# A change to a kernel

A Trainium2 kernel in raw Bass. Each change is traced through the code before it is run; then its result is given, and at the end why.

## The inputs

From the reference program:

~~~python
kernel_name = 'mk_perceiver_d1_seqx_r4_5e67eb'
~~~

The reference program's inputs, by name, type and shape:

~~~text
x: float32 [1, 128, 256]
ctx_1024: float32 [1, 12544, 256]
L0_xattn_Wq: float32 [256, 1024]
L0_xattn_Wk: float32 [256, 1024]
L0_xattn_Wv: float32 [256, 1024]
L0_xattn_Wo: float32 [1024, 256]
L0_attn_W_qkv: float32 [768, 256]
L0_attn_proj: float32 [16, 16, 128]
L0_attn_W_out: float32 [256, 256]
L0_attn_b_out: float32 [256]
L0_ffn_gate_w: float32 [16, 256]
L0_ffn_w1: float32 [16, 256, 1024]
L0_ffn_w2: float32 [16, 1024, 256]
~~~

## The kernel

This version passes the check below. Parts that the changes do not touch are left out, as marked.

~~~python
from contextlib import ExitStack
import concourse.bass as bass
from concourse import mybir
ALU = mybir.AluOpType
ACT = mybir.ActivationFunctionType
AX_X = mybir.AxisListType.X
F32 = mybir.dt.float32
F32R = mybir.dt.float32r
F16 = mybir.dt.float16
I32 = mybir.dt.int32
RMAX = bass.bass_isa.ReduceOp.max
P = 128
D = 256
KH = D // P
H = 16
DH = 64
INNER = H * DH
HP = H // 2
HD = D // H
F = 128
BANK = 512
GH = BANK // P
NG = H // GH
CT = 7
PAIRS = (CT + 1) // 2
STEPS = CT * 4
RING = 2 * CT
LESS = 12
EXP = 13
LOW = 14
WEIGH = 16
TURN = 8
MAX = 9
DIAG = 11
ROW = 11
SUM = 24
PR = 7
VW = DH + 2
AH = 7
VS = HD + 2
NE = 16
FF = 1024
FT = FF // P
CAP = 10
CS = 32
QE = P // CS
NQ = NE // QE
LOG_PSCALE = 11 * 0.6931471805599453
SCALE = DH ** -0.5
EPS = 1e-5
GELU_A = 0.7978845608028654
GELU_B = 0.044715
UNITS = 8
def perceiver_layer(nc, x, ctx_in, Wq, Wk, Wv, Wo, W_qkv, proj, W_out, b_out, gate_w, w1, w2, out):
    R = ctx_in.shape[1]
    NT = R // P
    NC = NT // CT
    assert R % (P * CT) == 0 and NC % 2 == 0 and NT % 2 == 0 and x.shape[1] == P
    assert CAP == max(int(1.25 * P / NE) + int(1.25 * P / NE) % 2, 4)
    with ExitStack() as ctx:
        def sb(name, shape, dt=F32):
            return ctx.enter_context(nc.sbuf_tensor(name, shape, dt))
        def sem(name):
            return ctx.enter_context(nc.semaphore(name))
        bank = [ctx.enter_context(nc.psum_tensor(f"pair{i}", [P, 2, BANK], F32)) for i in range(4)]
        def bk(i, n=BANK):
            return bank[i // 2][:, i % 2, 0:n]
        ident = sb("ident", [P, P])
        upper = sb("upper", [P, P])
        ones = sb("ones", [P, P])
        ones_r = sb("ones_r", [P, P], F32R)
        iota_i = sb("iota_i", [P, CS], I32)
        iota_f = sb("iota_f", [P, CS])
# ... lines 74 to 84 left out
        Oacc = sb("Oacc", [P, H, VW])
# ... lines 86 to 88 left out
        def part(n, at=None):
            at = place[0] if at is None else at
            place[0] = at + n
            return pool_[:, at:at + n]
# ... lines 93 to 97 left out
        raw = part(CT * D).rearrange("p (j k) -> p j k", j=CT)
# ... lines 99 to 106 left out
        Wv_sb = part(KH * INNER).rearrange("p (k n) -> p k n", k=KH)
        Vf = Vall[:, :].bitcast(F32)
        Pf = Pall[:, :].bitcast(F32)
        scan = [Vf[:, b * CT * D:(b + 1) * CT * D] for b in range(2)]
        squares = [Vf[:, b * CT * D:(b + 1) * CT * D] for b in range(2, 4)]
        Wo_sb = sb("Wo_sb", [P, HP, D])
        WqkvT = sb("WqkvT", [P, KH, 3 * D])
        WoutT = sb("WoutT", [P, KH, D])
# ... lines 115 to 124 left out
        blkmax = sb("blkmax", [P, H])
        fall = sb("fall", [P, H])
        alpha = sb("alpha", [P, H])
        chsq = sb("chsq", [P, 2])
        amax = sb("amax", [P, 4])
        gmax = sb("gmax", [P, 4])
        sigma = sb("sigma", [P, 4])
        lnp = sb("lnp", [P, 1])
        den = sb("den", [P, 2 * H])
        O = Vf[:, 0:INNER]
        OT = Vf[:, INNER:2 * INNER].rearrange("p (j l) -> p j l", j=HP)
        va = sb("va", [P, H, VS])
        free = 2 * INNER
        qkT = Vf[:, free + 4096:free + 4096 + 4 * P].rearrange("p (j l) -> p j l", j=4)
        kv = Vf[:, free + 4608:free + 4608 + H * VS].rearrange("p (h d) -> p h d", h=H)
        qp = Vf[:, free:free + 1024], Vf[:, free + 1024:free + 2048]
        kp = Vf[:, free + 2048:free + 3072], Vf[:, free + 3072:free + 4096]
        fneg = Pf[:, 0:BANK], Pf[:, BANK:2 * BANK]
        fexp = Pf[:, 2 * BANK:3 * BANK], Pf[:, 3 * BANK:4 * BANK]
        lg = sb("lg", [P, 8, NE])
        small = sb("small", [P, 8])
        oh = sb("oh", [P, CS])
        of = Oacc[:, :, :].rearrange("p h d -> p (h d)")
        comb = of[:, 0:NE * CS]
        disp = of[:, NE * CS:2 * NE * CS]
# ... lines 150 to 178 left out
        A_ready = sem("A_ready")
        wvhi_ready = sem("wvhi_ready")
        wv_ready = sem("wv_ready")
        scan_loaded = [sem(f"scan_loaded{b}") for b in range(2)]
        raw_loaded = sem("raw_loaded")
        sq_done = sem("sq_done")
        sq_merged = sem("sq_merged")
        tr_ready = sem("tr_ready")
        ctxhi_ready = sem("ctxhi_ready")
        ctxlo_ready = sem("ctxlo_ready")
# ... lines 189 to 200 left out
        shrunk = sem("shrunk")
# ... lines 202 to 204 left out
        gmax_ready = sem("gmax_ready")
        sig_ready = sem("sig_ready")
        vone_ready = sem("vone_ready")
        v_ready = sem("v_ready")
        vhi_ready = sem("vhi_ready")
        vlo_ready = sem("vlo_ready")
# ... lines 211 to 214 left out
        pv_done = sem("pv_done")
# ... lines 216 to 256 left out
        ctx_chunks = ctx_in.rearrange("a (c j p) k -> (a c) p j k", j=CT, p=P)
# ... lines 258 to 261 left out
        T_LAST = NG * NT
        def skip_first(eng, semaphore, count):
            if not isinstance(count, int) or count > 0:
                eng.wait_ge(semaphore, count)
        def acc_of(h):
            return bk(3 + h // GH % 2)[:, h % GH * (DH + 1):(h % GH + 1) * (DH + 1)]
        def tiles_of(p):
            return min(2, CT - 2 * p)
        def pair_at(i, k, lag, first, ahead):
            for p in range(PAIRS):
                t = STEPS - CT + 1 + 3 * p + lag
                if k == t and ahead:
                    return i + 1, p
                if k == t - STEPS and not first:
                    return i, p
            return None
        def values_at(n):
            return bk((2, 7)[n % 2])
        def late(i, k, lag, first, last):
            b = k - lag
            if (first and b < 0) or (last and b >= 0):
                return None
            return i * STEPS + b, b % STEPS
        def late_unit(i, k, lag, first, last):
            b = k - lag
            if b % CT or (first and b < 0) or (last and b >= 0):
                return None
            return i * NG + b // CT, b // CT % NG
        block = ctx.enter_context(nc.Block())
        @block.sync
        def _(sp):
            sp.dma_start(x_sb[:, :], x2d).then_inc(s_x, 16)
            sp.dma_start(Wk_sb, Wk.rearrange("(k p) n -> p k n", p=P)).then_inc(s_wk, 16)
            sp.dma_start(Wq_sb, Wq.rearrange("(k p) n -> p k n", p=P)).then_inc(s_wq, 16)
            sp.dma_start(Wv_sb, Wv.rearrange("(k p) n -> p k n", p=P)).then_inc(s_wv, 16)
            sp.dma_start(raw, ctx_chunks[0]).then_inc(raw_loaded, 16)
            for b in range(2):
                sp.dma_start(scan[b].rearrange("p (j k) -> p j k", j=CT), ctx_chunks[b]).then_inc(scan_loaded[b], 16)
            with sp.Fori(0, NC // 2 - 1) as i:
                for b in range(2):
                    sp.wait_ge(sq_done, i * 2 + (b + 1))
                    sp.dma_start(scan[b].rearrange("p (j k) -> p j k", j=CT), ctx_chunks[i * 2 + (b + 2)]
                                 ).then_inc(scan_loaded[b], 16)
            with sp.Fori(0, NC - 1) as i:
                sp.wait_ge(tr_ready, i * PAIRS + PAIRS)
                sp.dma_start(raw, ctx_chunks[i + 1]).then_inc(raw_loaded, 16)
            def load_unit(n):
                w, e = units[n]
                dst = unit[n % UNITS][:, :]
                if w is w1:
                    dst, src = dst.rearrange("p (k f) -> p k f", k=KH), w[e].rearrange("(k p) f -> p k f", p=P)
                else:
                    dst, src = dst.rearrange("p (t d) -> p t d", t=FT), w[e].rearrange("(t p) d -> p t d", p=P)
                sp.dma_start(dst, src).then_inc(unit_loaded[n % UNITS], 16)
            sp.wait_ge(p_ready, T_LAST)
            for n in range(UNITS):
                load_unit(n)
            for n in range(UNITS, len(units)):
                sp.wait_ge(unit_used, n - UNITS + 1)
                load_unit(n)
            sp.wait_ge(res_ready, 1)
            sp.dma_start(out2d, res).then_inc(stored, 16)
            sp.wait_ge(stored, 16)
        @block.gpsimd
        def _(pool):
            pool.memset(ident[:, :], 0.0).then_inc(pool_own, 1)
            pool.memset(ones[:, :], 1.0).then_inc(pool_own, 1)
            pool.memset(bd[:, :, :], 0.0).then_inc(bd_zero, 1)
            pool.wait_ge(pool_own, 2)
            pool.affine_select(out=ident[:, :], in_=ident[:, :], compare_op=ALU.not_equal, fill=1.0,
                               base=0, pattern=[[-1, P]], channel_multiplier=1).then_inc(ids, 1)
            pool.affine_select(out=upper[:, :], in_=ones[:, :], compare_op=ALU.is_ge, fill=0.0,
                               base=0, pattern=[[1, P]], channel_multiplier=-1).then_inc(ids, 1)
            pool.iota(iota_i[:, :], pattern=[[1, CS]], base=0, channel_multiplier=0).then_inc(ids, 1)
            pool.memset(Oacc[:, :, :], 0.0).then_inc(ids, 1)
            pool.memset(lnp[:, :], LOG_PSCALE).then_inc(ids, 1)
            pool.memset(amax[:, 0:1], 0.0).then_inc(sq_merged, 1)
            pool.memset(va[:, :, :], 1.0).then_inc(vone_ready, 1)
            with pool.Fori(0, NC // 2) as i:
                for b in range(2):
                    pool.wait_ge(sq_done, i * 2 + (b + 1))
                    pool.wait_ge(sq_merged, i * 2 + (b + 1))
                    pool.tensor_tensor(amax[:, 0:1], amax[:, 0:1], chsq[:, b:b + 1], ALU.add).then_inc(sq_merged, 1)
            pool.memset(V_hi[:, :, :, DH:DH + 1], 1.0).then_inc(vone_ready, 1)
            pool.wait_ge(wmax_ready, 1)
            pool.wait_ge(sq_merged, NC + 1)
            pool.partition_all_reduce(gmax[:, 0:2], amax[:, 0:2], P, RMAX).then_inc(gmax_ready, 1)
            def block_(i, first=False):
                for g in range(NG):
                    u = i * NG + g
                    hs4 = slice(g * GH, (g + 1) * GH)
                    pool.wait_ge(mnew_ready, u + 1)
                    pool.tensor_tensor(fall[:, hs4], mold[:, hs4], mnew[:, hs4].bitcast(F32), ALU.subtract
                                       ).then_inc(fall_ready, 1)
                    pool.wait_ge(alpha_ready, u + 1)
                    if not first:
                        pool.wait_ge(summed, u + (1 - NG))
                    pool.tensor_tensor(mold[:, hs4], mnew[:, hs4].bitcast(F32), ones[:, 0:GH], ALU.mult
                                       ).then_inc(mold_ready, 1)
                    for n in range(GH):
                        h = g * GH + n
                        ins = pool.tensor_scalar(Oacc[:, h, 0:DH + 1], Oacc[:, h, 0:DH + 1], alpha[:, h:h + 1],
                                                 None, ALU.mult)
                    ins.then_inc(shrunk, 1)
            block_(0, first=True)
            with pool.Fori(1, NC) as i:
                block_(i)
        @block.scalar
        def _(act):
            for r in range(6):
                act.dma_start(Wqkv_sb[r], W_qkv[r * P:(r + 1) * P, :]).then_inc(s_tail, 16)
# ... lines 373 to 381 left out
            def root(n):
                act.wait_ge(var_ready, n + 1)
                nc.scalar.activation(vstd[:, 1:2], vstd[:, 0:1], ACT.Sqrt).then_inc(std_ready, 1)
# ... lines 385 to 391 left out
            def split_hi(i, p, first):
                n = tiles_of(p)
                if not first:
                    act.wait_ge(s_ready, i * STEPS + (2 * p + n - CT))
                    act.wait_ge(v_ready, i * RING + (2 * p + n - CT))
                act.wait_ge(tr_ready, i * PAIRS + (p + 1))
                nc.scalar.copy(ctxT[:, 2 * p:2 * p + n, 0, :, :].rearrange("p j k r -> p j (k r)"),
                               bk(5, n * D).rearrange("p (j n) -> p j n", j=n)).then_inc(ctxhi_ready, 1)
            def square(c, b, n):
                act.wait_ge(scan_loaded[b], 16 * n)
                if not isinstance(c, int):
                    act.wait_ge(sq_merged, c)
                nc.scalar.activation(squares[b], scan[b], ACT.Square, accum_out=chsq[:, b:b + 1]
                                     ).then_inc(sq_done, 1)
            for b in range(2):
                square(b, b, 1)
            with act.Fori(1, NC // 2) as i:
                for b in range(2):
                    square(i * 2 + b, b, i + 1)
            act.wait_ge(wT_ps, 1)
            for n in range(3):
                nc.scalar.copy(WqkvT[:, :, :].rearrange("p k n -> p (k n)")[:, n * BANK:(n + 1) * BANK],
                               bk(4 + n)).then_inc(wT_ready, 1)
            nc.scalar.copy(WoutT[:, :, :].rearrange("p k n -> p (k n)"), bk(7)).then_inc(wT_ready, 1)
            act.wait_ge(wT_ps, 2)
            nc.scalar.copy(gateT[:, :, :].rearrange("p k n -> p (k n)"), bk(4, KH * NE)).then_inc(wT_ready, 1)
            for p in range(PAIRS):
                split_hi(0, p, True)
            act.wait_ge(gmax_ready, 1)
            nc.scalar.activation(sigma[:, 1:2], gmax[:, 0:1], ACT.Sqrt).then_inc(sig_ready, 1)
            act.wait_ge(sig_ready, 2)
            act.wait_ge(vone_ready, 2)
            act.wait_ge(ids, 5)
            act.wait_ge(wv_ready, 1)
            act.wait_ge(A_ready, 2 * NG)
            def block_(i, first=False, ahead=True, last=False):
                for k in range(STEPS if not last else EXP):
                    pair = None if last else pair_at(i, k, 1, first, ahead)
                    if pair:
                        split_hi(*pair, False)
                    if not last:
                        if not first or k >= RING:
                            act.wait_ge(d_ready, i * STEPS + (k + 1 - RING))
                        act.wait_ge(s_ready, i * STEPS + (k + 1))
                        nc.scalar.copy(ring[:, k % RING, :], bk(k % 2)).then_inc(copied, 1)
                        if k % 2 == 0:
                            half, j = k // RING, k % RING // 2
                            if not first:
                                act.wait_ge(pv_done, i * STEPS + ((CT, 3 * CT)[half] + j + 1 - STEPS))
                            act.wait_ge(v_ready, i * RING + (k // 2 + 1))
                            nc.scalar.activation(V_hi[:, j, half * 8:half * 8 + 8, 0:DH],
                                                 values_at(k // 2).rearrange("p (h d) -> p h d", d=DH),
                                                 ACT.Copy, scale=sigma[:, 0:1]).then_inc(vhi_ready, 1)
                    u = late_unit(i, k, ROW, first, last)
                    if u:
                        act.wait_ge(mrow_ps, u[0] + 1)
                        nc.scalar.copy(mrow[u[1] % 2], bk(6)).then_inc(mrow_ready, 1)
                        act.wait_ge(fall_ready, u[0] + 1)
                        hs4 = slice(u[1] * GH, (u[1] + 1) * GH)
                        nc.scalar.activation(alpha[:, hs4], fall[:, hs4], ACT.Exp, scale=SCALE).then_inc(alpha_ready, 1)
                    s = late(i, k, EXP, first, last)
                    if s:
                        if not (first and s[1] < PR):
                            act.wait_ge(pv_done, s[0] + (1 - PR))
                        act.wait_ge(d_ready, s[0] + 1)
                        nc.scalar.activation(P_hi[:, s[1] % PR, :], dbuf[s[1] % 2], ACT.Exp,
                                             bias=lnp[:, 0:1], scale=SCALE).then_inc(act_own, 1)
                        if not (first and s[1] < 2):
                            act.wait_ge(p_ready, s[0] - 1)
                        nc.scalar.activation(pfull[s[1] % 2], dbuf[s[1] % 2], ACT.Exp,
                                             bias=lnp[:, 0:1], scale=SCALE).then_inc(exp_done, 1)
# ... lines 463 to 485 left out
            def hidden(q):
                hp = bank[q % 2][:, :, :].rearrange("p a n -> p (a n)")
                act.wait_ge(unit_used, up_done[q])
                skip_first(act, g_ready, q)
                nc.scalar.mul(hs, hp, 0.5).then_inc(hcopy_ready, 1)
                nc.scalar.activation(hg, hp, ACT.Square).then_inc(hcopy_ready, 1)
                act.wait_ge(u_ready, q + 1)
                nc.scalar.activation(hg, hh, ACT.Tanh, scale=2 * GELU_A).then_inc(tanh_ready, 1)
            def hidden_T(q):
                act.wait_ge(hT_ps, q + 1)
                if q > 0:
                    act.wait_ge(unit_used, down_done[q - 1])
                nc.scalar.copy(hT.rearrange("p t n -> p (t n)"), bank[2][:, :, :].rearrange("p a n -> p (a n)")
                               ).then_inc(hT_ready, 1)
# ... lines 500 to 503 left out
        def _(dve_):
            steps = [0]
            def link(ins):
                steps[0] += 1
                ins.then_inc(dve, 1)
                dve_.wait_ge(dve, steps[0])
            v = nc.vector
            def layer_norm(n):
                link(v.bn_stats(st[:, :], x_sb[:, :]))
                link(v.bn_aggr(mv[:, :], st[:, :]))
                v.tensor_scalar(vstd[:, 0:1], mv[:, 1:2], EPS, None, ALU.add).then_inc(var_ready, 1)
                dve_.wait_ge(std_ready, n + 1)
                link(v.reciprocal(vstd[:, 0:1], vstd[:, 1:2]))
                v.tensor_scalar(xn[:, :], x_sb[:, :], mv[:, 0:1], vstd[:, 0:1], ALU.subtract, ALU.mult
                                ).then_inc(xn_ready, 1)
            def take_xnT(n, i):
                dve_.wait_ge(xnT_ps, n + 1)
                v.tensor_copy(xnT[:, :, :].rearrange("p k l -> p (k l)"), bk(i, D)).then_inc(xnT_ready, 1)
# ... lines 522 to 536 left out
            def split_lo(i, p):
                n = tiles_of(p)
                dve_.wait_ge(ctxhi_ready, i * PAIRS + (p + 1))
                hi, lo = [ctxT[:, 2 * p:2 * p + n, s, :, :].rearrange("p j k r -> p j (k r)") for s in range(2)]
                v.tensor_tensor(lo, bk(5, n * D).rearrange("p (j n) -> p j n", j=n), hi.bitcast(F32),
                                ALU.subtract).then_inc(ctxlo_ready, 1)
            dve_.wait_ge(s_wv, 16)
            link(v.tensor_copy(Wv_hi[:, :, :], Wv_sb))
            v.tensor_tensor(Wv_lo[:, :, :], Wv_sb, Wv_hi[:, :, :].bitcast(F32), ALU.subtract).then_inc(wv_ready, 1)
            v.tensor_reduce(amax[:, 1:2], Wv_sb.rearrange("p k n -> p (k n)"), AX_X, ALU.max,
                            apply_absolute_value=True).then_inc(wmax_ready, 1)
            for p in range(PAIRS):
                split_lo(0, p)
            dve_.wait_ge(sig_ready, 1)
            link(v.tensor_tensor(sigma[:, 2:3], sigma[:, 1:2], gmax[:, 1:2], ALU.mult))
            link(v.tensor_scalar(sigma[:, 2:3], sigma[:, 2:3], 1e-30, None, ALU.max))
            link(v.reciprocal(sigma[:, 3:4], sigma[:, 2:3]))
            link(v.tensor_scalar(sigma[:, 3:4], sigma[:, 3:4], 2048.0, None, ALU.mult))
            v.tensor_scalar(sigma[:, 0:1].bitcast(I32), sigma[:, 3:4].bitcast(I32), 0x7F800000, None,
                            ALU.bitwise_and).then_inc(sig_ready, 1)
            dve_.wait_ge(sig_ready, 2)
            def block_(i, first=False, ahead=True, last=False):
                for k in range(STEPS if not last else SUM - CT + 1):
                    pair = None if last else pair_at(i, k, 1, first, ahead)
                    if pair:
                        split_lo(*pair)
                    u = late_unit(i, k, MAX, first, last)
                    if u:
                        hs4 = slice(u[1] * GH, (u[1] + 1) * GH)
                        dve_.wait_ge(turned, u[0] + 1)
                        v.tensor_reduce(blkmax[:, hs4], bk(6).rearrange("p (h r) -> p h r", r=P), AX_X, ALU.max
                                        ).then_inc(blkmax_ready, 1)
                        dve_.wait_ge(blkmax_ready, u[0] + 1)
                        dve_.wait_ge(mold_ready, u[0] + 1)
                        v.tensor_tensor(mnew[:, hs4], mold[:, hs4], blkmax[:, hs4], ALU.max).then_inc(mnew_ready, 1)
                        dve_.wait_ge(mnew_ready, u[0] + 1)
                        if not (first and u[1] < 1):
                            dve_.wait_ge(mrow_ps, u[0])
                        v.tensor_tensor(diag[:, :, :], ident[:, :].unsqueeze(1).broadcast_to([P, GH, P]),
                                        mnew[:, hs4].bitcast(F32).unsqueeze(2).broadcast_to([P, GH, P]), ALU.mult
                                        ).then_inc(diag_ready, 1)
                    s = late(i, k, LESS, first, last)
                    if s:
                        if not (first and s[1] < 2):
                            dve_.wait_ge(exp_done, s[0] - 1)
                        if s[1] % CT == 0:
                            dve_.wait_ge(mrow_ready, i * NG + ((k - LESS) // CT + 1))
                        v.tensor_tensor(dbuf[s[1] % 2], ring[:, s[1] % RING, :], mrow[s[1] // CT % 2], ALU.subtract
                                        ).then_inc(d_ready, 1)
                    g, j = k // CT, k % CT
                    if not last:
                        dve_.wait_ge(copied, i * STEPS + (k + 1))
                        if j:
                            if j == 1:
                                if not (first and g < 2):
                                    dve_.wait_ge(turned, i * NG + (g - 1))
                            else:
                                dve_.wait_ge(topped, i * (NG * (CT - 1)) + (g * (CT - 1) + j - 1))
                            v.tensor_tensor(tops[g % 2], ring[:, (k - 1) % RING, :] if j == 1 else tops[g % 2],
                                            ring[:, k % RING, :], ALU.max).then_inc(topped, 1)
                        if k % 2 == 0:
                            half, jj = k // RING, k % RING // 2
                            dve_.wait_ge(vhi_ready, i * RING + (k // 2 + 1))
                            v.scalar_tensor_tensor(V_lo[:, jj, half * 8:half * 8 + 8, 0:DH],
                                                   values_at(k // 2).rearrange("p (h d) -> p h d", d=DH), sigma[:, 0:1],
                                                   V_hi[:, jj, half * 8:half * 8 + 8, 0:DH], ALU.mult, ALU.subtract
                                                   ).then_inc(vlo_ready, 1)
                    s = late(i, k, LOW, first, last)
                    if s:
                        dve_.wait_ge(exp_done, s[0] + 1)
                        v.tensor_tensor(P_lo[:, s[1] % PR, :], pfull[s[1] % 2], P_hi[:, s[1] % PR, :], ALU.subtract
                                        ).then_inc(p_ready, 1)
                    u = late_unit(i, k, SUM, first, last)
                    if u:
                        dve_.wait_ge(pv_done, u[0] * CT + CT)
                        dve_.wait_ge(shrunk, u[0] + 1)
                        of_unit = Oacc[:, u[1] * GH:(u[1] + 1) * GH, 0:DH + 1]
                        v.tensor_tensor(of_unit, of_unit,
                                        bk(3 + u[1] % 2, GH * (DH + 1)).rearrange("p (h d) -> p h d", h=GH),
                                        ALU.add).then_inc(summed, 1)
            block_(0, first=True)
            with dve_.Fori(1, NC - 1) as i:
                block_(i)
            block_(NC - 1, ahead=False)
            block_(NC, last=True)
            dve_.wait_ge(summed, NC * NG)
            link(v.tensor_scalar(den[:, 0:H], Oacc[:, :, DH], sigma[:, 0:1], None, ALU.mult))
            link(v.reciprocal(den[:, H:2 * H], den[:, 0:H]))
            for n in range(2):
                hs8 = slice(n * 8, n * 8 + 8)
# ... lines 627 to 631 left out
            layer_norm(1)
            take_xnT(1, 3)
            dve_.wait_ge(qkv_ps, 2)
            v.tensor_copy(va[:, :, 0:HD], bk(5, D).rearrange("p (h d) -> p h d", d=HD)).then_inc(qkv_ready, 1)
            def negative(n):
                skip_first(dve_, fexp_ready, n - 1)
                dve_.wait_ge(feat_ps, n + 1)
                v.tensor_scalar(fneg[n % 2], bk(n), 0.0, None, ALU.min).then_inc(neg_ready, 1)
            def feature(n):
                dst = (kp, qp)[n // 4][n % 4 // 2][:, n % 2 * BANK:(n % 2 + 1) * BANK]
                dve_.wait_ge(fexp_ready, n + 1)
                v.scalar_tensor_tensor(dst, bk(n), 0.0, fexp[n % 2], ALU.max, ALU.add).then_inc(feat_ready, 1)
# ... lines 644 to 676 left out
            link(v.scalar_tensor_tensor(lg[:, 5, :], bk(6, NE), -1.0, lg[:, 4, :], ALU.add, ALU.mult))
            link(v.tensor_reduce(small[:, 5:6], lg[:, 5, :], AX_X, ALU.add))
            link(v.tensor_tensor(lg[:, 6, :], lg[:, 4, :], lg[:, 1, :], ALU.mult))
            link(v.tensor_scalar(oh[:, :], iota_f[:, :], small[:, 5:6], None, ALU.is_equal))
            link(v.tensor_tensor(comb.rearrange("p (e c) -> p e c", c=CS),
                                 lg[:, 6, :].unsqueeze(2).broadcast_to([P, NE, CS]),
                                 oh[:, :].unsqueeze(1).broadcast_to([P, NE, CS]), ALU.mult))
            v.tensor_scalar(disp, comb, 0.0, None, ALU.is_gt).then_inc(comb_ready, 1)
            def gelu(q):
                dve_.wait_ge(hcopy_ready, 2 * q + 2)
                link(v.tensor_scalar(hg, hg, GELU_B, 1.0, ALU.mult, ALU.add))
                skip_first(dve_, hT_ps, q)
                v.tensor_tensor(hh, hg, hs, ALU.mult).then_inc(u_ready, 1)
                dve_.wait_ge(tanh_ready, q + 1)
                v.scalar_tensor_tensor(hh, hg, 1.0, hs, ALU.add, ALU.mult).then_inc(g_ready, 1)
            def take_y(q):
                skip_first(dve_, y_summed, q)
                dve_.wait_ge(unit_used, down_done[q])
                v.tensor_copy(y, bk(6, D)).then_inc(y_ready, 1)
# ... lines 696 to 701 left out
        def _(pe):
            def mm(out_, lhsT, rhs, start=True, stop=True):
                return pe.matmul(out_, lhsT, rhs, start=start, stop=stop, skip_group_check=True)
# ... lines 705 to 712 left out
            def transpose_tokens(n, i):
                pe.wait_ge(xn_ready, n + 1)
                for k in range(KH):
                    ins = pe.transpose(bk(i)[:, k * P:(k + 1) * P], xn[:, k * P:(k + 1) * P], ident[:, :])
                ins.then_inc(xnT_ps, 1)
                pe.wait_ge(xnT_ready, n + 1)
# ... lines 719 to 728 left out
            for r in (0, DH):
# ... lines 730 to 738 left out
                if not r:
                    ins.then_inc(A_even, 1)
            pe.wait_ge(A_ready, 2 * NG)
            def turn(i, p):
                pe.wait_ge(raw_loaded, i * 16 + 16)
                if not (isinstance(i, int) and i + p == 0):
                    pe.wait_ge(ctxlo_ready, i * PAIRS + p)
                for j in range(tiles_of(p)):
                    for k in range(KH):
                        ins = pe.transpose(bk(5)[:, (j * KH + k) * P:(j * KH + k + 1) * P],
                                           raw[:, 2 * p + j, k * P:(k + 1) * P], ident[:, :])
                ins.then_inc(tr_ready, 1)
            pe.wait_ge(s_tail, 16 * (11 + H))
            for k in range(KH):
                for r in range(6):
                    n = k * 6 + r
# ... lines 755 to 762 left out
                ins = pe.transpose(bk(4)[:, k * NE:(k + 1) * NE], gate_sb[:, k * P:(k + 1) * P], ident[0:NE, 0:NE])
            ins.then_inc(wT_ps, 1)
            pe.wait_ge(wT_ready, 5)
            for p in range(PAIRS):
                turn(0, p)
            pe.wait_ge(wv_ready, 1)
            PARTS = ((0, 0), (0, 1), (1, 0))
            def values(i, n):
                if not (isinstance(i, int) and i == 0 and n < 2):
                    pe.wait_ge(vlo_ready, i * RING + (n - 1))
                half, j = n // CT, n % CT
                for m, (s, w) in enumerate(PARTS):
                    for k in range(KH):
                        ins = mm(values_at(n), ctxT[:, j, s, k, :], (Wv_hi, Wv_lo)[w][:, k, half * BANK:(half + 1) * BANK],
                                 m + k == 0, m + k == 3)
                ins.then_inc(v_ready, 1)
            def scores(i, k, first):
                g, j = k // CT, k % CT
                if g == 0:
                    pe.wait_ge(ctxlo_ready, i * PAIRS + (j // 2 + 1))
                if not (first and k < 2):
                    pe.wait_ge(copied, i * STEPS + (k - 1))
                for m, (s, w) in enumerate(PARTS):
                    for h in range(KH):
                        ins = mm(bk(k % 2), ctxT[:, j, s, h, :], (A_hi, A_lo)[w][:, h, g * BANK:(g + 1) * BANK],
                                 m + h == 0, m + h == 3)
                ins.then_inc(s_ready, 1)
            def weigh(i, b, first):
# ... lines 791 to 797 left out
                for n in range(GH):
# ... lines 799 to 802 left out
                    ins = mm(acc_of(h), lo, V_hi[:, j, h, 0:DH + 1], False, False)
                ins.then_inc(pv_done, 1)
            def block_(i, first=False, ahead=True, last=False):
                for k in range(STEPS if not last else WEIGH + 2):
                    if not last:
                        pair = pair_at(i, k, 0, first, ahead)
                        if pair:
                            turn(*pair)
                        scores(i, k, first)
                    u = late_unit(i, k, DIAG, first, last)
                    if u:
                        pe.wait_ge(blkmax_ready, u[0] + 1)
                        pe.wait_ge(diag_ready, u[0] + 1)
                        mm(bk(6), ones_r[:, :], diag[:, :, :].rearrange("p h l -> p (h l)")).then_inc(mrow_ps, 1)
                    if not last:
                        if k % 2 == 0:
                            values(i, k // 2)
                    if k % 2:
                        for b in (k - WEIGH - 1, k - WEIGH):
                            if not (first and b < 0) and not (last and b >= 0):
                                weigh(i, b, first)
                    u = late_unit(i, k, TURN, first, last)
                    if u:
                        pe.wait_ge(topped, u[0] * (CT - 1) + (CT - 1))
                        if not (first and u[1] < 1):
                            pe.wait_ge(mrow_ready, u[0])
                        for n in range(GH):
                            ins = pe.transpose(bk(6)[:, n * P:(n + 1) * P], tops[u[1] % 2][:, n * P:(n + 1) * P], ident[:, :])
                        ins.then_inc(turned, 1)
# ... lines 832 to 897 left out
            def next_unit():
                n = done[0]
                done[0] += 1
                pe.wait_ge(unit_loaded[n % UNITS], 16 * (n // UNITS + 1))
                return unit[n % UNITS][:, :]
            def up(q):
                skip_first(pe, hcopy_ready, 2 * (q - 1))
                for j in range(QE):
                    w = next_unit().rearrange("p (k f) -> p k f", k=KH)
                    c0 = (q * QE + j) * CS
                    for half in range(2):
                        for k in range(KH):
                            ins = mm(bank[q % 2][j * CS:(j + 1) * CS, half, :], dispT[:, k, c0:c0 + CS],
                                     w[:, k, half * BANK:(half + 1) * BANK], k == 0, k == KH - 1)
                    ins.then_inc(unit_used, 1)
            def turn_hidden(q):
                pe.wait_ge(g_ready, q + 1)
                skip_first(pe, hT_ready, q)
                for t in range(FT):
                    ins = pe.transpose(bank[2][:, t // 4, t % 4 * P:(t % 4 + 1) * P], hh[:, t * P:(t + 1) * P], ident[:, :])
                ins.then_inc(hT_ps, 1)
            def down(q):
                pe.wait_ge(hT_ready, q + 1)
                skip_first(pe, y_ready, q)
                for j in range(QE):
                    w = next_unit().rearrange("p (t d) -> p t d", t=FT)
                    for t in range(FT):
                        ins = mm(bk(6)[j * CS:(j + 1) * CS, 0:D], hT[:, t, j * CS:(j + 1) * CS], w[:, t, :],
                                 t == 0, t == FT - 1)
                    ins.then_inc(unit_used, 1)
            def combine(q):
                pe.wait_ge(y_ready, q + 1)
                mm(bk(7, D), combT[:, q, :], y, q == 0, q == NQ - 1).then_inc(y_summed, 1)
# ... lines 931 to 939 left out
_INS = ["x", "ctx_1024", "L0_xattn_Wq", "L0_xattn_Wk", "L0_xattn_Wv", "L0_xattn_Wo", "L0_attn_W_qkv",
        "L0_attn_proj", "L0_attn_W_out", "L0_attn_b_out", "L0_ffn_gate_w", "L0_ffn_w1", "L0_ffn_w2"]
_OUTS = [((1, 128, 256), "float32")]
def kernel(**inputs):
# ... lines 944 to 949 left out
    for name in _INS:
        a = _np.ascontiguousarray(inputs[name])
        arrays[f"in_{name}_dram"] = a
        args.append(nc.dram_tensor(f"in_{name}_dram", a.shape, _mybir.dt.from_np(a.dtype), kind="ExternalInput").ap())
    for i, (shape, dtype) in enumerate(_OUTS):
        dt = _mybir.dt.from_np(_np.dtype(dtype))
        args.append(nc.dram_tensor(f"out_{i}_dram", shape, dt, kind="ExternalOutput").ap())
# ... lines 957 to 961 left out
~~~

## The check

Each version is built for the chip and then run in the instruction-level simulator with its race detector on. The run must end, and the outputs must be finite and agree with the reference within bounds. A version can fail by a data race, a semaphore race, a deadlock, NaN or inf, wrong values, a read of memory that it has not written, or a refusal by the build. The simulator fills memory that was never written with NaN and refuses most reads of bytes that still belong to an earlier tile. The race detector takes semaphore waits and drains, with what follows from them, as order. Queue order serves between TensorE's matmuls and transposes, except in the row-tile case below; on another engine it does not order a compute instruction's write after an earlier compute instruction's read, whatever the distance. It also counts as data races, when nothing orders them, two engines on one PSUM bank and 32-partition quadrant, reads included; two matmuls from different row tiles of one tiling mode into one bank and quadrant; and two Pool instructions in which different Q7 cores both read or both write the same 16 partitions, the cores being counted from each operand's start partition. A wait on an engine's compute instruction covers its earlier compute instructions. Most reads of SBUF or PSUM bytes last written under another tensor's name are refused, padding included.

## Change 1, to the kernel above

~~~diff
--- before.py
+++ after.py
@@ -34,6 +34,11 @@
 DIAG = 11
 ROW = 11
 SUM = 24
+SQ = 4
+SQ_STEP = 9
+SQ_SUM = 18
+RHO_STEP = 10
+SIG_OWN = 7
 PR = 7
 VW = DH + 2
 AH = 7
@@ -107,8 +112,6 @@
         Wv_sb = part(KH * INNER).rearrange("p (k n) -> p k n", k=KH)
         Vf = Vall[:, :].bitcast(F32)
         Pf = Pall[:, :].bitcast(F32)
-        scan = [Vf[:, b * CT * D:(b + 1) * CT * D] for b in range(2)]
-        squares = [Vf[:, b * CT * D:(b + 1) * CT * D] for b in range(2, 4)]
         Wo_sb = sb("Wo_sb", [P, HP, D])
         WqkvT = sb("WqkvT", [P, KH, 3 * D])
         WoutT = sb("WoutT", [P, KH, D])
@@ -125,25 +128,29 @@
         blkmax = sb("blkmax", [P, H])
         fall = sb("fall", [P, H])
         alpha = sb("alpha", [P, H])
-        chsq = sb("chsq", [P, 2])
-        amax = sb("amax", [P, 4])
-        gmax = sb("gmax", [P, 4])
-        sigma = sb("sigma", [P, 4])
+        squares = sb("squares", [P, CT * D // SQ])
+        chsq = sb("chsq", [P, SQ])
+        amax = sb("amax", [P, 1])
+        wmax = sb("wmax", [P, 2])
+        bound = sb("bound", [P, 4])
+        sigma = sb("sigma", [P, 1])
+        sigma_inv = sb("sigma_inv", [P, 1])
+        rho = sb("rho", [P, 1])
         lnp = sb("lnp", [P, 1])
-        den = sb("den", [P, 2 * H])
+        den = Pf[:, 5 * BANK + 8 * NE:5 * BANK + 8 * NE + 2 * H]
         O = Vf[:, 0:INNER]
         OT = Vf[:, INNER:2 * INNER].rearrange("p (j l) -> p j l", j=HP)
-        va = sb("va", [P, H, VS])
         free = 2 * INNER
         qkT = Vf[:, free + 4096:free + 4096 + 4 * P].rearrange("p (j l) -> p j l", j=4)
+        va = Vf[:, free + 4608 + H * VS:free + 4608 + 2 * H * VS].rearrange("p (h d) -> p h d", h=H)
         kv = Vf[:, free + 4608:free + 4608 + H * VS].rearrange("p (h d) -> p h d", h=H)
         qp = Vf[:, free:free + 1024], Vf[:, free + 1024:free + 2048]
         kp = Vf[:, free + 2048:free + 3072], Vf[:, free + 3072:free + 4096]
         fneg = Pf[:, 0:BANK], Pf[:, BANK:2 * BANK]
         fexp = Pf[:, 2 * BANK:3 * BANK], Pf[:, 3 * BANK:4 * BANK]
-        lg = sb("lg", [P, 8, NE])
+        lg = Pf[:, 5 * BANK:5 * BANK + 8 * NE].rearrange("p (r e) -> p r e", r=8)
         small = sb("small", [P, 8])
-        oh = sb("oh", [P, CS])
+        oh = Pf[:, 6 * BANK:6 * BANK + CS]
         of = Oacc[:, :, :].rearrange("p h d -> p (h d)")
         comb = of[:, 0:NE * CS]
         disp = of[:, NE * CS:2 * NE * CS]
@@ -179,10 +186,12 @@
         A_ready = sem("A_ready")
         wvhi_ready = sem("wvhi_ready")
         wv_ready = sem("wv_ready")
-        scan_loaded = [sem(f"scan_loaded{b}") for b in range(2)]
         raw_loaded = sem("raw_loaded")
         sq_done = sem("sq_done")
-        sq_merged = sem("sq_merged")
+        sq_ps = sem("sq_ps")
+        sig_own = sem("sig_own")
+        rho_ready = sem("rho_ready")
+        inv_ready = sem("inv_ready")
         tr_ready = sem("tr_ready")
         ctxhi_ready = sem("ctxhi_ready")
         ctxlo_ready = sem("ctxlo_ready")
@@ -295,15 +304,9 @@
             sp.dma_start(Wq_sb, Wq.rearrange("(k p) n -> p k n", p=P)).then_inc(s_wq, 16)
             sp.dma_start(Wv_sb, Wv.rearrange("(k p) n -> p k n", p=P)).then_inc(s_wv, 16)
             sp.dma_start(raw, ctx_chunks[0]).then_inc(raw_loaded, 16)
-            for b in range(2):
-                sp.dma_start(scan[b].rearrange("p (j k) -> p j k", j=CT), ctx_chunks[b]).then_inc(scan_loaded[b], 16)
-            with sp.Fori(0, NC // 2 - 1) as i:
-                for b in range(2):
-                    sp.wait_ge(sq_done, i * 2 + (b + 1))
-                    sp.dma_start(scan[b].rearrange("p (j k) -> p j k", j=CT), ctx_chunks[i * 2 + (b + 2)]
-                                 ).then_inc(scan_loaded[b], 16)
             with sp.Fori(0, NC - 1) as i:
                 sp.wait_ge(tr_ready, i * PAIRS + PAIRS)
+                sp.wait_ge(sq_done, i * SQ + SQ)
                 sp.dma_start(raw, ctx_chunks[i + 1]).then_inc(raw_loaded, 16)
             def load_unit(n):
                 w, e = units[n]
@@ -335,17 +338,9 @@
             pool.iota(iota_i[:, :], pattern=[[1, CS]], base=0, channel_multiplier=0).then_inc(ids, 1)
             pool.memset(Oacc[:, :, :], 0.0).then_inc(ids, 1)
             pool.memset(lnp[:, :], LOG_PSCALE).then_inc(ids, 1)
-            pool.memset(amax[:, 0:1], 0.0).then_inc(sq_merged, 1)
-            pool.memset(va[:, :, :], 1.0).then_inc(vone_ready, 1)
-            with pool.Fori(0, NC // 2) as i:
-                for b in range(2):
-                    pool.wait_ge(sq_done, i * 2 + (b + 1))
-                    pool.wait_ge(sq_merged, i * 2 + (b + 1))
-                    pool.tensor_tensor(amax[:, 0:1], amax[:, 0:1], chsq[:, b:b + 1], ALU.add).then_inc(sq_merged, 1)
             pool.memset(V_hi[:, :, :, DH:DH + 1], 1.0).then_inc(vone_ready, 1)
             pool.wait_ge(wmax_ready, 1)
-            pool.wait_ge(sq_merged, NC + 1)
-            pool.partition_all_reduce(gmax[:, 0:2], amax[:, 0:2], P, RMAX).then_inc(gmax_ready, 1)
+            pool.partition_all_reduce(wmax[:, 0:1], amax[:, 0:1], P, RMAX).then_inc(gmax_ready, 1)
             def block_(i, first=False):
                 for g in range(NG):
                     u = i * NG + g
@@ -353,19 +348,23 @@
                     pool.wait_ge(mnew_ready, u + 1)
                     pool.tensor_tensor(fall[:, hs4], mold[:, hs4], mnew[:, hs4].bitcast(F32), ALU.subtract
                                        ).then_inc(fall_ready, 1)
+                    pool.wait_ge(rho_ready, i + 1)
                     pool.wait_ge(alpha_ready, u + 1)
                     if not first:
                         pool.wait_ge(summed, u + (1 - NG))
                     pool.tensor_tensor(mold[:, hs4], mnew[:, hs4].bitcast(F32), ones[:, 0:GH], ALU.mult
                                        ).then_inc(mold_ready, 1)
+                    pool.tensor_tensor(Oacc[:, hs4, DH], Oacc[:, hs4, DH], alpha[:, hs4], ALU.mult)
                     for n in range(GH):
                         h = g * GH + n
-                        ins = pool.tensor_scalar(Oacc[:, h, 0:DH + 1], Oacc[:, h, 0:DH + 1], alpha[:, h:h + 1],
-                                                 None, ALU.mult)
+                        ins = pool.tensor_scalar(Oacc[:, h, 0:DH], Oacc[:, h, 0:DH], alpha[:, h:h + 1], rho[:, 0:1],
+                                                 ALU.mult, ALU.mult)
                     ins.then_inc(shrunk, 1)
             block_(0, first=True)
             with pool.Fori(1, NC) as i:
                 block_(i)
+            pool.wait_ge(pv_done, T_LAST)
+            pool.memset(va, 1.0).then_inc(vone_ready, 1)
         @block.scalar
         def _(act):
             for r in range(6):
@@ -397,17 +396,16 @@
                 act.wait_ge(tr_ready, i * PAIRS + (p + 1))
                 nc.scalar.copy(ctxT[:, 2 * p:2 * p + n, 0, :, :].rearrange("p j k r -> p j (k r)"),
                                bk(5, n * D).rearrange("p (j n) -> p j n", j=n)).then_inc(ctxhi_ready, 1)
-            def square(c, b, n):
-                act.wait_ge(scan_loaded[b], 16 * n)
-                if not isinstance(c, int):
-                    act.wait_ge(sq_merged, c)
-                nc.scalar.activation(squares[b], scan[b], ACT.Square, accum_out=chsq[:, b:b + 1]
-                                     ).then_inc(sq_done, 1)
-            for b in range(2):
-                square(b, b, 1)
-            with act.Fori(1, NC // 2) as i:
-                for b in range(2):
-                    square(i * 2 + b, b, i + 1)
+            def square(i, n):
+                act.wait_ge(raw_loaded, i * 16 + 16)
+                if n == 0 and not isinstance(i, int):
+                    act.wait_ge(sq_ps, i)
+                if not (isinstance(i, int) and i + n == 0):
+                    act.wait_ge(sq_done, i * SQ + n)
+                src = raw.rearrange("p j k -> p (j k)")[:, n * CT * D // SQ:(n + 1) * CT * D // SQ]
+                nc.scalar.activation(squares[:, :], src, ACT.Square, accum_out=chsq[:, n:n + 1]).then_inc(sq_done, 1)
+            for n in range(SQ):
+                square(0, n)
             act.wait_ge(wT_ps, 1)
             for n in range(3):
                 nc.scalar.copy(WqkvT[:, :, :].rearrange("p k n -> p (k n)")[:, n * BANK:(n + 1) * BANK],
@@ -417,10 +415,7 @@
             nc.scalar.copy(gateT[:, :, :].rearrange("p k n -> p (k n)"), bk(4, KH * NE)).then_inc(wT_ready, 1)
             for p in range(PAIRS):
                 split_hi(0, p, True)
-            act.wait_ge(gmax_ready, 1)
-            nc.scalar.activation(sigma[:, 1:2], gmax[:, 0:1], ACT.Sqrt).then_inc(sig_ready, 1)
-            act.wait_ge(sig_ready, 2)
-            act.wait_ge(vone_ready, 2)
+            act.wait_ge(vone_ready, 1)
             act.wait_ge(ids, 5)
             act.wait_ge(wv_ready, 1)
             act.wait_ge(A_ready, 2 * NG)
@@ -436,12 +431,16 @@
                         nc.scalar.copy(ring[:, k % RING, :], bk(k % 2)).then_inc(copied, 1)
                         if k % 2 == 0:
                             half, j = k // RING, k % RING // 2
+                            if k == 0:
+                                act.wait_ge(sig_ready, i + 1)
                             if not first:
                                 act.wait_ge(pv_done, i * STEPS + ((CT, 3 * CT)[half] + j + 1 - STEPS))
                             act.wait_ge(v_ready, i * RING + (k // 2 + 1))
                             nc.scalar.activation(V_hi[:, j, half * 8:half * 8 + 8, 0:DH],
                                                  values_at(k // 2).rearrange("p (h d) -> p h d", d=DH),
-                                                 ACT.Copy, scale=sigma[:, 0:1]).then_inc(vhi_ready, 1)
+                                                 ACT.Copy, scale=sigma[:, :]).then_inc(vhi_ready, 1)
+                    if ahead and not last and SQ_STEP <= k < SQ_STEP + 2 * SQ and (k - SQ_STEP) % 2 == 0:
+                        square(i + 1, (k - SQ_STEP) // 2)
                     u = late_unit(i, k, ROW, first, last)
                     if u:
                         act.wait_ge(mrow_ps, u[0] + 1)
@@ -543,18 +542,44 @@
             dve_.wait_ge(s_wv, 16)
             link(v.tensor_copy(Wv_hi[:, :, :], Wv_sb))
             v.tensor_tensor(Wv_lo[:, :, :], Wv_sb, Wv_hi[:, :, :].bitcast(F32), ALU.subtract).then_inc(wv_ready, 1)
-            v.tensor_reduce(amax[:, 1:2], Wv_sb.rearrange("p k n -> p (k n)"), AX_X, ALU.max,
+            v.tensor_reduce(amax[:, 0:1], Wv_sb.rearrange("p k n -> p (k n)"), AX_X, ALU.max,
                             apply_absolute_value=True).then_inc(wmax_ready, 1)
+            def take_squares(i):
+                dve_.wait_ge(sq_ps, i + 1)
+                v.tensor_reduce(bound[:, 0:1], bk(5, SQ), AX_X, ALU.add).then_inc(sig_own, 1)
+            take_squares(0)
             for p in range(PAIRS):
                 split_lo(0, p)
+            dve_.wait_ge(gmax_ready, 1)
+            link(v.tensor_tensor(wmax[:, 1:2], wmax[:, 0:1], wmax[:, 0:1], ALU.mult))
+            def bound_values(i):
+                first = isinstance(i, int)
+                dve_.wait_ge(sig_own, i * SIG_OWN + 1)
+                if first:
+                    v.tensor_copy(bound[:, 1:2], bound[:, 0:1]).then_inc(sig_own, 1)
+                else:
+                    v.tensor_tensor(bound[:, 1:2], bound[:, 1:2], bound[:, 0:1], ALU.add).then_inc(sig_own, 1)
+                dve_.wait_ge(sig_own, i * SIG_OWN + 2)
+                v.tensor_scalar(bound[:, 2:3], bound[:, 1:2], wmax[:, 1:2], 1e-30, ALU.mult, ALU.max).then_inc(sig_own, 1)
+                dve_.wait_ge(sig_own, i * SIG_OWN + 3)
+                v.reciprocal(bound[:, 3:4], bound[:, 2:3]).then_inc(sig_own, 1)
+                dve_.wait_ge(sig_own, i * SIG_OWN + 4)
+                v.tensor_scalar(bound[:, 2:3], bound[:, 3:4], 2048.0 ** 2, None, ALU.mult).then_inc(sig_own, 1)
+                dve_.wait_ge(sig_own, i * SIG_OWN + 5)
+                b = bound[:, :].bitcast(I32)
+                v.tensor_scalar(b[:, 3:4], b[:, 2:3], 0x7F800000, 1, ALU.bitwise_and, ALU.logical_shift_right
+                                ).then_inc(sig_own, 1)
+                dve_.wait_ge(sig_own, i * SIG_OWN + 6)
+                v.tensor_scalar(b[:, 2:3], b[:, 3:4], 127 << 22, None, ALU.add).then_inc(sig_own, 1)
+            def scale_values(i):
+                dve_.wait_ge(sig_own, i * SIG_OWN + SIG_OWN)
+                v.tensor_scalar(sigma[:, :].bitcast(I32), bound[:, 2:3].bitcast(I32), 0x7F800000, None,
+                                ALU.bitwise_and).then_inc(sig_ready, 1)
+            bound_values(0)
+            scale_values(0)
             dve_.wait_ge(sig_ready, 1)
-            link(v.tensor_tensor(sigma[:, 2:3], sigma[:, 1:2], gmax[:, 1:2], ALU.mult))
-            link(v.tensor_scalar(sigma[:, 2:3], sigma[:, 2:3], 1e-30, None, ALU.max))
-            link(v.reciprocal(sigma[:, 3:4], sigma[:, 2:3]))
-            link(v.tensor_scalar(sigma[:, 3:4], sigma[:, 3:4], 2048.0, None, ALU.mult))
-            v.tensor_scalar(sigma[:, 0:1].bitcast(I32), sigma[:, 3:4].bitcast(I32), 0x7F800000, None,
-                            ALU.bitwise_and).then_inc(sig_ready, 1)
-            dve_.wait_ge(sig_ready, 2)
+            v.reciprocal(sigma_inv[:, :], sigma[:, :]).then_inc(inv_ready, 1)
+            v.memset(rho[:, :], 1.0).then_inc(rho_ready, 1)
             def block_(i, first=False, ahead=True, last=False):
                 for k in range(STEPS if not last else SUM - CT + 1):
                     pair = None if last else pair_at(i, k, 1, first, ahead)
@@ -594,11 +619,25 @@
                                 dve_.wait_ge(topped, i * (NG * (CT - 1)) + (g * (CT - 1) + j - 1))
                             v.tensor_tensor(tops[g % 2], ring[:, (k - 1) % RING, :] if j == 1 else tops[g % 2],
                                             ring[:, k % RING, :], ALU.max).then_inc(topped, 1)
+                        if k == 0 and not first:
+                            dve_.wait_ge(sig_ready, i + 1)
+                        if k == RHO_STEP and not first:
+                            dve_.wait_ge(shrunk, i * NG)
+                            dve_.wait_ge(inv_ready, i)
+                            v.tensor_tensor(rho[:, :], sigma[:, :], sigma_inv[:, :], ALU.mult).then_inc(rho_ready, 1)
+                            dve_.wait_ge(rho_ready, i + 1)
+                            v.reciprocal(sigma_inv[:, :], sigma[:, :]).then_inc(inv_ready, 1)
+                        if k == SQ_SUM + 1 and ahead:
+                            take_squares(i + 1)
+                            bound_values(i + 1)
+                        if k == STEPS - 1 and ahead:
+                            dve_.wait_ge(vlo_ready, i * RING + RING)
+                            scale_values(i + 1)
                         if k % 2 == 0:
                             half, jj = k // RING, k % RING // 2
                             dve_.wait_ge(vhi_ready, i * RING + (k // 2 + 1))
                             v.scalar_tensor_tensor(V_lo[:, jj, half * 8:half * 8 + 8, 0:DH],
-                                                   values_at(k // 2).rearrange("p (h d) -> p h d", d=DH), sigma[:, 0:1],
+                                                   values_at(k // 2).rearrange("p (h d) -> p h d", d=DH), sigma[:, :],
                                                    V_hi[:, jj, half * 8:half * 8 + 8, 0:DH], ALU.mult, ALU.subtract
                                                    ).then_inc(vlo_ready, 1)
                     s = late(i, k, LOW, first, last)
@@ -620,7 +659,7 @@
             block_(NC - 1, ahead=False)
             block_(NC, last=True)
             dve_.wait_ge(summed, NC * NG)
-            link(v.tensor_scalar(den[:, 0:H], Oacc[:, :, DH], sigma[:, 0:1], None, ALU.mult))
+            link(v.tensor_scalar(den[:, 0:H], Oacc[:, :, DH], sigma[:, :], None, ALU.mult))
             link(v.reciprocal(den[:, H:2 * H], den[:, 0:H]))
             for n in range(2):
                 hs8 = slice(n * 8, n * 8 + 8)
@@ -632,6 +671,7 @@
             layer_norm(1)
             take_xnT(1, 3)
             dve_.wait_ge(qkv_ps, 2)
+            dve_.wait_ge(vone_ready, 2)
             v.tensor_copy(va[:, :, 0:HD], bk(5, D).rearrange("p (h d) -> p h d", d=HD)).then_inc(qkv_ready, 1)
             def negative(n):
                 skip_first(dve_, fexp_ready, n - 1)
@@ -677,10 +717,10 @@
             link(v.scalar_tensor_tensor(lg[:, 5, :], bk(6, NE), -1.0, lg[:, 4, :], ALU.add, ALU.mult))
             link(v.tensor_reduce(small[:, 5:6], lg[:, 5, :], AX_X, ALU.add))
             link(v.tensor_tensor(lg[:, 6, :], lg[:, 4, :], lg[:, 1, :], ALU.mult))
-            link(v.tensor_scalar(oh[:, :], iota_f[:, :], small[:, 5:6], None, ALU.is_equal))
+            link(v.tensor_scalar(oh, iota_f[:, :], small[:, 5:6], None, ALU.is_equal))
             link(v.tensor_tensor(comb.rearrange("p (e c) -> p e c", c=CS),
                                  lg[:, 6, :].unsqueeze(2).broadcast_to([P, NE, CS]),
-                                 oh[:, :].unsqueeze(1).broadcast_to([P, NE, CS]), ALU.mult))
+                                 oh.unsqueeze(1).broadcast_to([P, NE, CS]), ALU.mult))
             v.tensor_scalar(disp, comb, 0.0, None, ALU.is_gt).then_inc(comb_ready, 1)
             def gelu(q):
                 dve_.wait_ge(hcopy_ready, 2 * q + 2)
@@ -741,13 +781,20 @@
             pe.wait_ge(A_ready, 2 * NG)
             def turn(i, p):
                 pe.wait_ge(raw_loaded, i * 16 + 16)
-                if not (isinstance(i, int) and i + p == 0):
+                if p:
                     pe.wait_ge(ctxlo_ready, i * PAIRS + p)
+                else:
+                    pe.wait_ge(sig_own, i * SIG_OWN + 1)
                 for j in range(tiles_of(p)):
                     for k in range(KH):
                         ins = pe.transpose(bk(5)[:, (j * KH + k) * P:(j * KH + k + 1) * P],
                                            raw[:, 2 * p + j, k * P:(k + 1) * P], ident[:, :])
                 ins.then_inc(tr_ready, 1)
+            def sum_squares(i):
+                if not isinstance(i, int):
+                    pe.wait_ge(ctxlo_ready, i * PAIRS)
+                pe.wait_ge(sq_done, i * SQ + SQ)
+                mm(bk(5, SQ), ones[:, :], chsq[:, :]).then_inc(sq_ps, 1)
             pe.wait_ge(s_tail, 16 * (11 + H))
             for k in range(KH):
                 for r in range(6):
@@ -763,6 +810,7 @@
                 ins = pe.transpose(bk(4)[:, k * NE:(k + 1) * NE], gate_sb[:, k * P:(k + 1) * P], ident[0:NE, 0:NE])
             ins.then_inc(wT_ps, 1)
             pe.wait_ge(wT_ready, 5)
+            sum_squares(0)
             for p in range(PAIRS):
                 turn(0, p)
             pe.wait_ge(wv_ready, 1)
@@ -805,6 +853,8 @@
             def block_(i, first=False, ahead=True, last=False):
                 for k in range(STEPS if not last else WEIGH + 2):
                     if not last:
+                        if k == SQ_SUM and ahead:
+                            sum_squares(i + 1)
                         pair = pair_at(i, k, 0, first, ahead)
                         if pair:
                             turn(*pair)
~~~

### Trace

1. Hunks in order.
 - Constants `SQ=4`, `SQ_STEP=9`, `SQ_SUM=18`, `RHO_STEP=10`, `SIG_OWN=7`.
 - `scan` and the old `squares` in `Vf` go.
 - New or resized small SBUF tensors `squares`, `chsq`, `amax`, `wmax`, `bound`, `sigma`, `sigma_inv`, `rho`.
 - `den`, `lg`, `oh` move into `Pf`; `va` moves into `Vf`.
 - Semaphores `scan_loaded`, `sq_merged` go; `sq_ps`, `sig_own`, `rho_ready`, `inv_ready` come.
 - SP: scan loads go; the `raw` reload also waits `sq_done`.
 - Pool: square merging goes; reduce of one column; a `rho` factor; `va` memset at the end.
 - Act: `square` reads `raw` in four pieces; `sig_ready` is waited per chunk.
 - DVE: `take_squares`, `bound_values`, `scale_values`, `rho`, `sigma_inv`.
 - PE: `sum_squares` into bank 5; `turn(i,0)` waits `sig_own`.

2. `raw`. SP reloads chunk i+1 after `tr_ready` i*4+4 and `sq_done` i*4+4, so PE's transposes and Act's four squares of chunk i are over. Act reads chunk i+1 at k=9,11,13,15 after `raw_loaded` (i+1)*16+16. Pieces are 7*256/4 = 448 columns, matching `squares`. Each square waits `sq_done` i*4+n, the full prior count, so `squares` has ordered rewrites. The later weight loads wait `p_ready` T_LAST, which follows Act's last exponentials and therefore its last squares.

3. `i+1` in `block_(0)` is the Python int 1. Three tests use `isinstance(i, int)`, so do they misfire for chunk 1?
 - `square(1,0)` skips `sq_ps`. Its hazard is PE reading `chsq` for chunk 0. Act already waited `tr_ready` 1 in `split_hi(0,0)`; that transpose follows the squares matmul on PE, and the Trainium skill's TensorE page says matmuls complete in program order. Ordered.
 - `sum_squares(1)` skips `ctxlo_ready`. PE has passed `scores` k=6, which waits `ctxlo_ready` 6//2+1 = 4, so bank 5 is free.
 - `bound_values(1)` takes the `tensor_copy` branch, so chunk 0's sum is lost from the running bound.

4. Does the lost sum spoil values? `sigma` for chunk 1 must only keep chunk 1's own V in fp16. With S the chunk's sum of squares, |v| ≤ sqrt(S)*16*wmax, and sigma ≤ 2048/(sqrt(S)*wmax), giving at most 32768. Later chunks add from chunk 1 on, always including their own. `rho` is the ratio of two powers of two and carries any rise or fall. Harmless.

5. The root by exponent. `(bits & 0x7F800000) >> 1` is e*2^22, and adding 127<<22 gives (e+127)*2^22. Both are exact in fp32, nine significant bits at most; the largest is 381*2^22, below 2^31. Masking afterwards leaves 2^floor(E/2). Both ops of the first instruction are bitwise; the second is arithmetic alone. With the floor 1e-30, 2048² / 1e-30 is about 4e36, finite.

6. `sig_own` counts: take 1, copy/add 2, product 3, reciprocal 4, scale 5, shift 6, add 7. `scale_values(i)` waits 7i+7. Each step waits the previous one, so rewrites of `bound[:,2:3]` and `[:,3:4]` are ordered. The read of `bound[:,2:3]` by `scale_values(i)` is covered by `sig_ready` i+1, waited in the prologue or at k=0. Only DVE increments `sig_own`.

7. Bank 5. `sum_squares(i+1)` at k=18 waits `ctxlo_ready` (i+1)*4; the last split of chunk i is at DVE k=4. DVE reads four columns at k=19 after `sq_ps`. `turn(i+1,0)` at k=22 waits `sig_own` 7(i+1)+1, that read. In the prologue `wT_ready` 5 clears Act's copy of bank 5 first. `ones` as operand: PE's lines waiting on `ids` are left out, but PE already transposes with `ident`, whose `ids` increment follows Pool's `pool_own` 2 wait, so an order on `ident` also orders `ones`.

8. `sigma`. Chunk i+1's value is written at k=27 after `vlo_ready` i*14+14. Fourteen even steps give that count by k=26. Each V_lo waited `vhi_ready`, so Act's reads are over; the `rho` and `sigma_inv` reads at k=10 are earlier DVE instructions covered by the same wait. Readers wait `sig_ready` i+1 at k=0 on Act and DVE.

9. `rho`. In block i DVE at k=10 waits `shrunk` 4i. Could that lock? Pool's last unit of chunk i-1 needs `alpha_ready`, from Act at ROW k=4, fed by DVE's diag of k=2 and PE's DIAG k=4. It needs `summed` through chunk i-2, done at block i-1 k=17, and `rho_ready` i from the previous block. All precede k=10. Pool then issues `fall` for unit 4i before its `rho_ready` i+1 wait, so Act's k=11 is not held. No cycle. `inv_ready`: one in the prologue, one per later block, so i at block i; `sigma_inv` is rewritten after `rho_ready` i+1.

10. Meaning of the accumulator. Pool scales unit (i,g) by alpha and `rho` after `summed` covers (i-1,g) and before chunk i is added. The count column gets alpha alone, and `den` multiplies by the final `sigma`. Consistent. The column product and the head products touch disjoint bytes; `shrunk` on the last covers the rest.

11. Removed waits. Pool's `sq_merged` wait also ordered its `Oacc` memset before the first product. Is that lost? Pool waits `alpha_ready`, and Act waited `ids` 5, which includes that memset. Kept by another path. `amax` is now one column, wholly written by DVE's reduce. V_hi's ones are memset without a preceding scan, and Act waits `vone_ready` 1.

12. Moved buffers. `va` sits at floats 6944 to 7232 of `Vf`, `kv` ending at 6944. Old `squares` reached 7168; the allocation line is left out, though seven tiles by 16 heads by VW=66, hi and lo in fp16, make 7392 floats. Pool waits `pv_done` T_LAST, every reader of V, then fills it; DVE waits `vone_ready` 2 before writing values. `lg` is 2560 to 2688, `den` 2688 to 2720, `oh` 3072 to 3104; two rings of 7*512 fp16 make 3584 floats. `den` is written after the last `summed`, hence after the last `pv_done`. Whether some left-out name shares floats above 2048 of `Pf` cannot be seen.

13. Stall of PE at k=18: it waits `sq_done` (i+1)*4+4, from Act k=15. Act needs `s_ready` through k=15, DVE steps up to 15 and `pv_done` of at most i*28-4 there; PE has issued all of it by k=17. Act at k=0 waits `sig_ready` from DVE k=27, which needs only Act's finished steps. No cycle.

14. SBUF space: `squares` adds 1792 bytes per partition, while `va`, `lg`, `den`, `oh` give back 1920. No growth of note.

15. Weighing: no ordering fault, cycle or value fault follows from printed lines. The riskiest new access is the rewrite of `sigma` while V is scaled; `dve_.wait_ge(vlo_ready, i * RING + RING)` closes it. The remaining doubt is unseen overlap in `Pf` and `Vf`. A pass is forecast.

Verdict before the run: it passes the check (chance of passing: 85 in 100).

### Result

The version passed the check.

## Why change 1 passed

A near version deadlocked:

~~~text
DeadlockException: Deadlock detected!
simulate(): machine quiescent with 23 timeline(s) still parked — deadlock:
  core 0 I-1504: parked on SemWait { wait: SyncWait { sync_type: semaphore, id: 132, ant_name: Some("ctxhi_ready"), wait_mode: sem_ge_imm, wait_value: Some(1), wait_reg: None }, receive_overhead_ns: 7 }
  core 0 I-154: parked on SemWait { wait: SyncWait { sync_type: semaphore, id: 138, ant_name: Some("mnew_ready"), wait_mode: sem_ge_imm, wait_value: Some(1), wait_reg: None }, receive_overhead_ns: 35 }
[cut]
~~~

From that version to this one:

~~~diff
--- before.py
+++ after.py
@@ -545,4 +545,8 @@
             v.tensor_reduce(amax[:, 0:1], Wv_sb.rearrange("p k n -> p (k n)"), AX_X, ALU.max,
                             apply_absolute_value=True).then_inc(wmax_ready, 1)
+            def take_squares(i):
+                dve_.wait_ge(sq_ps, i + 1)
+                v.tensor_reduce(bound[:, 0:1], bk(5, SQ), AX_X, ALU.add).then_inc(sig_own, 1)
+            take_squares(0)
             for p in range(PAIRS):
                 split_lo(0, p)
@@ -550,7 +554,5 @@
             link(v.tensor_tensor(wmax[:, 1:2], wmax[:, 0:1], wmax[:, 0:1], ALU.mult))
             def bound_values(i):
-                dve_.wait_ge(sq_ps, i + 1)
                 first = isinstance(i, int)
-                v.tensor_reduce(bound[:, 0:1], bk(5, SQ), AX_X, ALU.add).then_inc(sig_own, 1)
                 dve_.wait_ge(sig_own, i * SIG_OWN + 1)
                 if first:
@@ -627,4 +629,5 @@
                             v.reciprocal(sigma_inv[:, :], sigma[:, :]).then_inc(inv_ready, 1)
                         if k == SQ_SUM + 1 and ahead:
+                            take_squares(i + 1)
                             bound_values(i + 1)
                         if k == STEPS - 1 and ahead:
~~~

The weakest place is the start-up order on DVE. PE's `turn(0, 0)` waits `sig_own` 1, through `pe.wait_ge(sig_own, i * SIG_OWN + 1)`. Act's `split_hi(0, 0, True)` waits `tr_ready` 1 from that turn, and DVE's `split_lo(0, 0)` waits `ctxhi_ready` 1 from Act. So DVE must make the first `sig_own` increment before its first split. The passing version does so: `take_squares(0)` stands before `for p in range(PAIRS): split_lo(0, p)`. It needs only `sq_ps` 1, whose matmul PE issues before `turn(0, 0)`.

In the near version the `tensor_reduce` of bank 5, which makes that increment, was inside `bound_values`, called after the splits. DVE then waited for Act, Act for PE and PE for DVE. The message agrees: I-1504 is parked on `ctxhi_ready` with value 1, which only `split_lo(0, 0)` requests. I-154, parked on `mnew_ready` 1, is likely Pool's first block waiting further down the line. PE's and Act's parked waits are not among the printed lines.

The rule comes from the code: waits on one engine run in program order, and an increment behind a blocked wait never fires. The early reduce also reads the sums in bank 5 before the transposes overwrite them.

On a chip. No chip run of this version is shown, and a pass in the simulator leaves that open.

The trace in hindsight. The pass was foreseen, but no step closed the loop that the near version died in. Step 7 came nearest: it tied `turn(i+1,0)` to DVE's read, yet for the prologue it checked only `wT_ready` 5 and `ones`. Steps 9 and 13 looked for cycles only inside the blocks, at k=10, k=18 and k=0, and step 15 ranked the `sigma` rewrite as the riskiest access.

Step 3 is false in "Three tests use `isinstance(i, int)`": the added code has four, two in `square`, one in `bound_values` and one in `sum_squares`. Three of them treat chunk 1 like chunk 0, as listed there; the second in `square` also tests `i + n == 0` and does not.

Step 12 rested on left-out allocations of `Vall` and `Pall`, and step 7 on left-out waits for `ids`; the pass settles both for the simulator.

To carry over. When a wait is added in front of a producer, trace the start-up order on every engine: the awaited increment must not stand behind a wait that this producer feeds. Check the prologue apart from the loop, whose order can differ.
